# A change to a kernel

A Trainium2 kernel in Tile. Each change is traced through the code before it is run; then its result is given, and at the end why.

## The inputs

From the reference program:

~~~python
kernel_name = 'mk_adj_preln_d2_adj_512_122af1'
def setup_inputs(seed: int = 0):
    np.random.seed(seed)
    _w = jnp.asarray
    def _rec_inputs():
        import jax
        import jax.numpy as jnp
        _gk = jax.random.key(seed)
        x = -0.0002928 + 1 * jax.random.normal(jax.random.fold_in(_gk, 1), (3327, 512), jnp.float32)
        _a = jax.random.bernoulli(jax.random.fold_in(_gk, 2), 0.00480914, (3327, 3327))
        _a = jnp.logical_or(_a, jnp.swapaxes(_a, -1, -2))
        _a = jnp.logical_or(_a, jnp.eye(3327, dtype=bool))
        _af = _a.astype(jnp.float32)
        _af = _af * jax.random.uniform(jax.random.fold_in(_gk, 3), (3327, 3327), jnp.float32, 0.05, 5.41998)
        adj = _af
        return x, adj
    x, adj = _rec_inputs()
    def _L0_gnn_setup():
        import jax, jax.numpy as jnp
        import numpy as np
        N = 8192
        D = 512
        key = jax.random.key(seed)
        ks = jax.random.split(key, 6)
        s = 1.0 / np.sqrt(D)
        return {'x': jax.random.normal(ks[0], (N, D), jnp.float32), 'spatial_encoding': jax.random.normal(ks[1], (N, N), jnp.float32), 'edge_encoding': jax.random.normal(ks[2], (N, N), jnp.float32), 'Wq': jax.random.normal(ks[3], (D, D), jnp.float32) * s, 'bq': jnp.zeros((D,), jnp.float32), 'Wk': jax.random.normal(ks[4], (D, D), jnp.float32) * s, 'bk': jnp.zeros((D,), jnp.float32), 'Wv': jax.random.normal(ks[5], (D, D), jnp.float32) * s, 'bv': jnp.zeros((D,), jnp.float32)}
    _L0_gnn_all = _L0_gnn_setup()
    _L0_gnn_in = {k: v for k, v in _L0_gnn_all.items() if k in ('Wq', 'bq', 'Wk', 'bk', 'Wv', 'bv', )}
    del _L0_gnn_all
    def _L1_gnn_setup():
        import jax, jax.numpy as jnp
        import numpy as np
        N = 4096
        D_IN = 512
        D_OUT = 512
        key = jax.random.key(seed)
        k1, k2, k3 = jax.random.split(key, 3)
        X = jax.random.normal(k1, (N, D_IN), dtype=jnp.float32)
        A = jax.random.uniform(k2, (N, N), dtype=jnp.float32)
        W = jax.random.normal(k3, (D_OUT, D_IN), dtype=jnp.float32) * (1.0 / np.sqrt(D_IN))
        return {'X': X, 'A': A, 'W': W}
    _L1_gnn_all = _L1_gnn_setup()
    _L1_gnn_in = {k: v for k, v in _L1_gnn_all.items() if k in ('W', )}
    del _L1_gnn_all
    return {
        "x": x,
        "adj": adj,
        "L0_gnn_Wq": _L0_gnn_in["Wq"],
        "L0_gnn_bq": _L0_gnn_in["bq"],
        "L0_gnn_Wk": _L0_gnn_in["Wk"],
        "L0_gnn_bk": _L0_gnn_in["bk"],
        "L0_gnn_Wv": _L0_gnn_in["Wv"],
        "L0_gnn_bv": _L0_gnn_in["bv"],
        "L1_gnn_W": _L1_gnn_in["W"],
    }
~~~

## The kernel

This version passes the check below. Parts that the changes do not touch are left out, as marked.

~~~python
import itertools
import math
from contextlib import ExitStack, contextmanager
import concourse.bass as bass
import concourse.tile as tile
from concourse import mybir
from concourse.masks import make_identity
from concourse._compat import with_exitstack
F32 = mybir.dt.float32
AF = mybir.ActivationFunctionType
ALU = mybir.AluOpType
AX = mybir.AxisListType
P = 128
# ... lines 14 to 17 left out
ORDER = ("p5", "p1", "p6", "p7", "p2", "p3", "p4")
B_OF = {"p1": "B11", "p2": "B21", "p3": "B22", "p4": "T4", "p5": "T1", "p6": "T2", "p7": "T3"}
A_OF = {"p1": "A11", "p2": "A12", "p3": "S4", "p4": "A22", "p5": "S1", "p6": "S2", "p7": "S3"}
SUMS = ("S3", "S1", "S2", "S4")
HALF = 13
# ... lines 23 to 25 left out
H = tuple(n * P for n in HT)
Q = tuple(n * P // 2 for n in HT)
ROW = tuple(STRIPS[s] + y * HT[s] + k for y in range(2) for s in range(2) for k in range(HT[s]))
@with_exitstack
def graph_layers_kernel(
    ctx: ExitStack,
    tc: tile.TileContext,
    x: bass.AP,
    adjT: bass.AP,
    wq: bass.AP,
    wk: bass.AP,
    wvT: bass.AP,
    bq: bass.AP,
    bv: bass.AP,
    w1T: bass.AP,
    out: bass.AP,
    bad: bass.AP,
):
    nc = tc.nc
    N = out.shape[0]
    NP, D = x.shape
    DC = D // P
    NT = NP // P
    scale = 1.0 / math.sqrt(D)
    E = D // 2
    def pieces(n):
        m = n - n % 16
        return [(0, m), (m, n)] if m and m < n else [(0, n)]
    def store(dst, src, n, queue=nc.gpsimd):
        for a, z in pieces(n):
            queue.dma_start(dst[a:z], src[a:z])
    arena = ctx.enter_context(tc.tile_pool(name="arena", bufs=1))
    banks = ctx.enter_context(tc.tile_pool(name="banks", bufs=1, space=bass.MemoryType.PSUM))
    def large(k, shape, name):
        return arena.tile(shape, F32, name=name, tag=f"large{k}")
    def mid(k, shape, name):
        return arena.tile(shape, F32, name=name, tag=f"mid{k}")
    def half(k, shape, name):
        return arena.tile(shape, F32, name=name, tag=f"half{k}")
    def bank(k, name):
        return banks.tile([P, BW], F32, name=name, tag=f"bank{k}")
    def ring(*slots):
        turn = itertools.cycle(slots)
        def take(shape, name):
            kind, k = next(turn)
            return kind(k, shape, name)
        return take
    @contextmanager
    def in_order(*engines):
        traced = nc.cur_bb.bb.instructions
        before = traced[-1]
        yield
        begin = next(k for k in reversed(range(len(traced))) if traced[k] is before) + 1
        last = {}
        for ins in traced[begin:]:
            if ins.engine in engines:
                if ins.engine in last:
                    tc.add_manual_dep(ins, last[ins.engine].name,
                                      mybir.DependencyInfo(mybir.DependencyClass.NoSync, mybir.DependencyReason.DATA),
                                      reason="in_order")
                last[ins.engine] = ins
    const = ctx.enter_context(tc.tile_pool(name="const", bufs=1))
    dram = ctx.enter_context(tc.tile_pool(name="dram", bufs=1, space=bass.MemoryType.DRAM))
    small = ctx.enter_context(tc.tile_pool(name="small", bufs=4))
    ident = const.tile([P, P], F32, name="ident")
    make_identity(nc, ident)
    mhalf = const.tile([P, 1], F32, name="mhalf")
    nc.vector.memset(mhalf, -0.5)
    ones = const.tile([P, 1], F32, name="ones")
    nc.vector.memset(ones, 1.0)
    pad = const.tile([P, 1], F32, name="pad")
    nc.vector.memset(pad, 0.0)
    if N < NP:
        nc.gpsimd.affine_select(pad, pad, pattern=[[0, 1]], compare_op=ALU.is_gt, fill=-1000.0,
                                base=N - (NT - 1) * P, channel_multiplier=-1)
    padding = const.tile([P, 1], F32, name="padding")
    nc.vector.tensor_scalar(padding, pad, -1e-3, None, op0=ALU.mult)
    bq_sb = const.tile([P, DC], F32, name="bq_sb")
    tot = const.tile([P, NT], F32, name="tot")
    E_AT = {"A12": 0, "A22": 1, "A11": 2, "S1": 3, "S3": 4, "S2": 5, "S4": 6}
    qd = dram.tile([P, DC, NP], F32, name="qd")
    pd = [[dram.tile([P, len(E_AT), H[s]], F32, name=f"p{s}_{t}") for t in range(HALF)] for s in range(2)]
    sumd = [[dram.tile([P, len(SUMS), H[s]], F32, name=f"sum{s}_{t}") for t in range(HALF)] for s in range(2)]
    totd = dram.tile([1, NP], F32, name="totd")
    x1d = [dram.tile([P, D], F32, name=f"x1d{i}") for i in range(NT)]
# ... lines 111 to 119 stand in the diff
        yield nc.vector.tensor_add(b[5], b[3], b[4])
        yield nc.vector.tensor_sub(b[6], b[1], b[3])
        yield nc.vector.tensor_sub(b[7], b[2], b[5])
    def diagonal(a, r0, c0):
        lo, hi = max(r0, c0), min(r0 + P, c0 + a.shape[-1])
        return (slice(lo - c0, hi - c0), ident[:, lo - r0 : hi - r0]) if lo < hi else None
    def norm(src):
        st = small.tile([P, 6], F32, name="st")
        nc.vector.bn_stats(st, src)
        mv = small.tile([P, 2], F32, name="mv")
        nc.vector.bn_aggr(mv, st)
        ve = small.tile([P, 1], F32, name="ve")
        nc.vector.tensor_scalar(ve, mv[:, 1:2], EPS, None, op0=ALU.add)
        rstd = small.tile([P, 1], F32, name="rstd")
        nc.gpsimd.tensor_tensor(rstd, ve, mhalf, op=ALU.pow)
        def bias():
            nb = small.tile([P, 1], F32, name="nb")
            nc.vector.scalar_tensor_tensor(nb, mv[:, 0:1], -1.0, rstd, op0=ALU.mult, op1=ALU.mult)
            return nb
        return rstd, bias
    PACKS = ((0, 4), (4, 3), (7, 3), (10, 3))
    TURN = (1, 2, 0, 3)
    A = {"m1": 0, "p2": 1, "p4": 2, "p5": 3, "p6": 4, "p7": 5, "p3": 6}
    B = {"m1": 0, "p2": 2, "p3": 3, "p5": 4, "p6": 5, "p7": 6, "p4": 7}
    hp = [large(k, [P, 7, 2, n * P], f"hp{k}") for k, (_, n) in enumerate(PACKS)]
    def h_of(t, product, c):
        k = next(k for k, (a, n) in enumerate(PACKS) if a <= t < a + n)
        o = (t - PACKS[k][0]) * P
        return hp[k][:, A[product], c, o : o + P]
    def psum_ring(*ks):
        turn = itertools.cycle(ks)
        return lambda name: bank(next(turn), name)
    x_bank, y_bank, z_bank, tp_bank = psum_ring(0, 1), psum_ring(2, 3), psum_ring(4, 5), psum_ring(6, 7)
    class Chain:
        before = None
        def __init__(self, product, first, more, last):
            X, Y, Z = x_bank("X"), y_bank("Y"), z_bank("Z")
            product(Y, "m1", True)
            first(0, Y, -1)
            product(Z, "p5", True)
            first(3, Z, -1)
            product(X, "p2", True)
            more(0, X)
            product(Y, "p6", False)
            first(1, Y, -1)
            Chain.finish()
            product(Z, "p3", False)
            more(1, Z)
            product(Y, "p7", False)
            more(3, Y)
            def rest():
                product(Y, "p4", False)
                first(2, Y, 1)
                last()
            Chain.before = rest
        @staticmethod
        def finish():
            if Chain.before:
                Chain.before()
            Chain.before = None
    x_ring = ring(*((mid, k) for k in range(6, 15)), (half, 13), (half, 14))
    n_ring = ring(*((mid, k) for k in range(4)))
    def load_x(i, queue=nc.sync):
        xt = x_ring([P, D], "xt")
        queue.dma_start(xt, x[ROW[i] * P : (ROW[i] + 1) * P])
        return xt
    order = [(k, t + y * HALF) for k in TURN for t in range(PACKS[k][0], sum(PACKS[k])) for y in range(2)]
    def blocks(slots, name):
        return [b[:, k] for b in (half(j, [P, 2, 2, E], name) for j in slots) for k in range(2)]
    w_q, w_k = ([half(k, [P, 2, D], name) for k in slots] for name, slots in (("wq", (0, 1)), ("wk", (2, 3))))
    first = {}
    for c in range(DC):
        for w, src, queue in ((w_q, wq, nc.sync), (w_k, wk, nc.scalar)):
            queue.dma_start(w[c // 2][:, c % 2], src[c * P : (c + 1) * P])
        if c > 0:
            for (_, i), queue in zip(order[2 * c - 2 : 2 * c], (nc.sync, nc.scalar)):
                first[i] = load_x(i, queue)
    nc.sync.dma_start(bq_sb, bq)
    M = blocks(range(4, 8), "M")
    u = const.tile([P, DC], F32, name="u")
# ... lines 200 to 202 left out
    for _ in range(8):
# ... lines 204 to 209 left out
    for r in range(DC):
        for z in range(2):
            turned = -scale if r < 2 and z == 0 else scale
            nc.scalar.mul(M[2 * (r // 2) + z][:, r % 2], ps[r][:, z * E : (z + 1) * E], turned)
    nc.vector.scalar_tensor_tensor(M[4], M[0], -1.0, M[1], op0=ALU.mult, op1=ALU.subtract)
    for _ in four_differences(M, 1):
        pass
    def h_transposed(k):
        a, n = PACKS[k]
        for _, i in (o for o in order if o[0] == k):
            xt = first.pop(i) if i in first else load_x(i)
# ... lines 221 to 266 left out
    for k, then in itertools.zip_longest(TURN, TURN[1:]):
        if then is not None:
# ... lines 269 to 285 left out
    def more_queries(n, qt):
        wd = Q[groups[n][0]]
        qt += [half(k, [P, 2, Q[0]], "qt")[:, :, :wd] for k in q_slots[n % 2][4:]]
        for _ in four_differences(qt):
            yield
        nc.scalar.mul(qt[0], qt[0], -1.0)
        yield
# ... lines 293 to 300 left out
    class Pair:
# ... lines 302 to 306 left out
        def to(self, dst):
            return dst[self.s][self.t][:, :, self.c : self.c + self.wd]
        def sum_of_adjacency(self, m):
# ... lines 310 to 313 left out
            parts = ((0, 0), (0, 1)) if m == 0 else ((1, 1), (0, 1))
            nc.vector.tensor_add(o, *(g[k][:, y] for k, y in parts))
            for k, y in parts:
# ... lines 317 to 319 left out
            if m == 1:
                nc.gpsimd.dma_start(self.to(sumd)[:, 0:2], self.o)
        def multiply(self, qt):
# ... lines 323 to 328 left out
            def first(n, ps, sign):
                nc.vector.scalar_tensor_tensor(a[n], a[n], 2.0, ps[:, :wd], op0=ALU.mult,
                                               op1=ALU.add if sign > 0 else ALU.subtract)
                if n == 2:
                    nc.scalar.activation(g[1], g[1], AF.Exp, **({"bias": pad} if self.t == HALF - 1 else {}))
                    nc.gpsimd.dma_start(self.to(pd)[:, 0:2], g[1])
# ... lines 335 to 344 left out
        def s1(self):
            s1 = self.g[0][:, 1]
            nc.vector.tensor_add(s1, s1, self.g[1][:, 1])
            nc.gpsimd.dma_start(self.to(pd)[:, 2:4], self.g[0])
        def s2(self):
            nc.vector.tensor_add(self.e[:, 1], self.g[0][:, 0], self.g[0][:, 1])
            nc.gpsimd.dma_start(self.to(pd)[:, 4:6], self.e)
        def s4(self):
            self.last = fours[:, self.t % 2, : self.wd]
            nc.vector.tensor_add(self.last, self.e[:, 1], self.g[1][:, 0])
            nc.gpsimd.dma_start(self.to(pd)[:, 6], self.last)
# ... lines 356 to 363 left out
        def total(self, m, own=None):
            if self.t < HALF - 1:
                return
            acc, ps = Pair.acc, own or tp_bank("tot")
# ... lines 368 to 377 left out
    steps = [(n, t) for n in range(len(groups)) for t in range(HALF)]
    def fetch(k):
        if k < len(steps):
            pairs[k] = Pair(*steps[k])
    def beside_of(k):
        def on(j, what, *args):
            if 0 <= j < len(steps):
                getattr(pairs[j], what)(*args)
        def difference():
            if k < len(steps) and steps[k][1] >= 6:
# ... lines 388 to 398 left out
    for _ in more_queries(0, coming):
        pass
# ... lines 401 to 404 left out
    more_of = iter(())
    with in_order(*(e.engine for e in (nc.vector, nc.tensor, nc.gpsimd, nc.sync))):
        for k, (n, t) in enumerate(steps):
# ... lines 408 to 415 left out
        k = len(steps)
        beside = beside_of(k)
        for what in beside[:2]:
            what()
        Chain.finish()
        for what in (*beside[5:], *beside_of(k + 1)[:2]):
            what()
# ... lines 423 to 426 left out
    steps_of_scores = steps
    ROLE = {"p1": 0, "p6": 2, "p7": 4, "p5": 6, "p2": 7, "p3": 1, "p4": 5, "p8": 3}
    def seven():
        return {r: bank(ROLE[r], r) for r in ("p6", "p7", "p5", "p2", "p3", "p4", "p1")}
    verdict = []
    def judge():
# ... lines 433 to 447 left out
        verdict.append(ps)
    def judged():
        ps, one = verdict[0], small.tile([1, 4], F32, name="one")
        nc.vector.reduce_sum(one[:, 0:1], ps[:1, :NT], axis=AX.X)
        nc.vector.tensor_reduce(one[:, 1:2], ps[:1, P : 2 * P], axis=AX.X, op=ALU.max)
        nc.vector.tensor_reduce(one[:, 2:3], ps[:1, 2 * P : 3 * P], axis=AX.X, op=ALU.min)
        nc.vector.scalar_tensor_tensor(one[:, 3:4], one[:, 2:3], RATIO, one[:, 1:2], op0=ALU.mult, op1=ALU.is_ge)
        nc.vector.scalar_tensor_tensor(one[:, 3:4], one[:, 0:1], NT * P - 0.5, one[:, 3:4], op0=ALU.is_ge, op1=ALU.mult)
        nc.vector.tensor_scalar(bad, one[:, 3:4], 0.5, None, op0=ALU.is_lt)
# ... lines 457 to 467 left out
    def prepare():
        wv_w1.append(weights(wvT))
        bvs.append(half(11, [P, D], "bv_sb"))
        nc.sync.dma_start(bvs[0], bass.AP(tensor=bv.tensor, offset=bv.offset, ap=[[0, P], [1, D]]))
        LD = adjT.shape[1]
# ... lines 473 to 481 left out
    def other_weights():
        b11, b21, b22, t1, t2, t3 = blocks((11, 12, 13), "w1")
        b12, t4 = (mid(k, [P, 2, E], "w1") for k in (10, 11))
        W.extend((b11, b12, b21, b22, t1, t2, t3, t4))
        for z in range(2):
            for y in range(2):
                block = w1T[z * E : (z + 1) * E, y * E : (y + 1) * E]
                nc.sync.dma_start(W[2 * z + y], block.rearrange("(c p) e -> p c e", p=P))
        differences.append(four_differences(W))
    def difference():
        next(differences[0])
    def turn_sign():
        nc.scalar.mul(W[0], W[0], -1.0)
    nsd = const.tile([P, NT], F32, name="nsd")
    parts = {}
    def view(k, j):
        if k not in parts:
            n = PACKS[k][1]
            parts[k] = large(k, [P, n, 4, Q[0]], f"part{k}")
        return parts[k][:, j]
    def turns(*views):
        turn = itertools.cycle(views)
        return lambda: view(*next(turn))
    a_ring = turns((0, 0), (0, 1), (0, 2), (0, 3), (1, 0))
    o_ring3 = turns((1, 1), (1, 2), (2, 0))
    b_ring = ring(*((half, k) for k in (0, 1, 2, 3, 8, 9, 10)))
    r_ring = ring(*((half, k) for k in (4, 5, 6, 7)))
    cts = {}
    def set_up():
        free = [view(k, j)[:, 2 * m : 2 * m + 2] for k, j in ((2, 2), (3, 0), (3, 1), (3, 2)) for m in range(2)]
        free = [f.rearrange("p a w -> p (a w)") for f in free] + [mid(k, [P, H[0]], f"ct{k}") for k in range(10)]
        for s in range(2):
            cts[s] = [[free.pop()[:, : H[s]] for d in range(DC)] for y in range(2)]
        cts["to"] = [free.pop() for k in range(2)]
    spare = [(mid, k) for k in range(10, 15)]
    job_ring = ring(*spare[2:], (half, 14))
    x_slots = [lambda k=k: view(2, 1).rearrange("p a w -> p (a w)")[:, k * D : (k + 1) * D] for k in range(3)]
    x_slots = itertools.cycle([*x_slots, lambda: mid(10, [P, D], "xt")])
    h_ring = ring((mid, 11))
    ts_slots = [lambda k=k: view(2, 1).rearrange("p a w -> p (a w)")[:, k * D : (k + 1) * D] for k in range(3)]
    ts_slots = itertools.cycle([*ts_slots, *(lambda k=k: mid(k, [P, D], "ts") for k in range(12, 15))])
    xr_ring = ring(*spare[:3], (half, 14))
    out_ring = ring((half, 12), (half, 13), *spare[3:])
    xr_last = ring(*((half, k) for k in (4, 5, 6)))
    out_last = ring((half, 12), (half, 13), *spare[2:], (half, 14))
    def left(g, s, what, t):
        js = [HALF - 1] if t is None else [t, t + PAIRS]
        a = a_ring().rearrange("p a w -> p (a w)")[:, : len(js) * H[s]].rearrange("p (k w) -> p k w", k=len(js))
        diagonals = []
        for k, j in enumerate(js):
            if g == 0:
                nc.sync.dma_start(a[:, k], pd[s][j][:, E_AT[what], :])
                continue
            if what in SUMS:
                nc.sync.dma_start(a[:, k], sumd[s][j][:, SUMS.index(what), :])
                continue
            y, z = int(what[1]) - 1, int(what[2]) - 1
            r0, c0 = ROW[z * HALF + j] * P, STRIPS[s] * P + y * H[s]
            nc.sync.dma_start(a[:, k], adjT[r0 : r0 + P, c0 : c0 + H[s]])
            d = diagonal(a[:, k], r0, c0)
            if d:
                diagonals.append((a[:, k, d[0]], d[1]))
        return a.rearrange("p k (y w) -> p k y w", y=2), diagonals
    class Right:
        def __init__(self, g, r, t):
            self.g, self.r = g, r
            self.its = (HALF - 1,) if t is None else (t, t + PAIRS)
            self.n = len(self.its)
            self.t2 = t2d[g][PAIRS if t is None else t]
        def rows(self, dst, h, z):
            for k, i in enumerate(self.its):
                src = rowd[self.g][ROW[h * HALF + i]]
                nc.sync.dma_start(dst[:, k], src if z is None else src[:, z * E : (z + 1) * E])
        def load(self):
            n, r = self.n, self.r
            self.b = b_ring([P, 8, P], "b")
            self.own = self.b[:, 0 : 2 * n].rearrange("p (k z) e -> p k (z e)", k=n)
            if r in ("p5", "p6"):
                self.two = r_ring([P, 2, D], "rows")[:, :n]
                self.rows(self.two, 0, None)
            if r in ("p7", "p4"):
                self.one = r_ring([P, 2, E], "rows")[:, :n]
                if r == "p7":
                    self.rows(self.one, 1, 1)
                else:
                    nc.sync.dma_start(self.one, self.t2[:, 0 : 2 * n].rearrange("p (k z) e -> p k (z e)", k=n))
            if r != "p5":
                self.rows(self.own, *{"p1": (0, 0), "p6": (1, 1), "p7": (0, 1), "p2": (1, 0), "p3": (1, 1), "p4": (1, 0)}[r])
# ... lines 570 to 585 stand in the diff
        def load(self):
# ... lines 587 to 597 stand in the diff
                for k, (y, z) in enumerate(((0, 0), (0, 1), (1, 0), (1, 1))):
                    yield nc.tensor.matmul(ps[("p2", "p3", "p4", "p8")[k]][:, :w], b[:, z], a[:, 0, y],
                                           start=k == 3, stop=True)
                return
            o, first = self.o, [("p1", 0, a[:, 0, 0])]
            seven = [("p6", 5, o[:, 2]), ("p7", 6, o[:, 0]), ("p5", 4, o[:, 1]),
                     ("p2", 2, a[:, 1, 0]), ("p3", 3, o[:, 3]), ("p4", 7, a[:, 1, 1])]
            for r, i, m in seven + first if self.t == 0 else first + seven:
                yield nc.tensor.matmul(ps[r][:, :w], b[:, i], m, start=self.t == 0,
                                       stop=self.t == PAIRS - 1 and r in ("p1", "p5", "p6", "p7"))
    flags = []
    class Gather:
        def __init__(self, r, s, last):
            ct, hw, qw = cts[s], H[s], Q[s]
            def region(y, z):
                return [ct[y][2 * z + k] for k in range(2)]
            self.r, self.last, self.place = r, last, {"p5": (1, 1), "p1": (0, 0)}.get(r)
            self.to = region(*self.place) if self.place else [cts["to"][k][:, :hw] for k in range(2)]
            self.width = qw
            self.spots = ((0, slice(0, qw)), (1, slice(0, qw)), (0, slice(qw, hw)), (1, slice(qw, hw)))
            self.regions = [region(y, z) for y in range(2) for z in range(2)]
        def parts(self, of):
            return [of[k][:, w] for k, w in self.spots]
        def first(self, ps):
            p = {k: ps[k][:, : self.width] for k in ("p1", "p6", "p7", "p5")}
            c11, c12, c21, c22 = self.parts(self.to)
            nc.scalar.copy(c11, p["p1"])
            nc.vector.tensor_sub(c22, p["p6"], c11)
            nc.vector.tensor_add(c21, c22, p["p7"])
            nc.vector.tensor_sub(c12, c22, p["p5"])
            nc.vector.tensor_sub(c22, c21, p["p5"])
            if self.last:
                for o, c, op in zip(self.parts(self.regions[2]), (c11, c12, c21, c22), (ALU.add, ALU.subtract, ALU.add, ALU.add)):
                    nc.vector.tensor_tensor(o, o, c, op=op)
        def rest(self, ps):
            p = {k: ps[k][:, : self.width] for k in ("p2", "p3", "p4", "p8")}
            if self.last:
                flags.append(nc.values_load(bad, min_val=0, max_val=1))
                for o, k in zip(self.parts(self.regions[2]), p):
                    nc.vector.tensor_add(o, o, p[k])
                return
            c11, c12, c21, c22 = self.parts(self.to)
            nc.vector.tensor_add(c11, c11, p["p2"])
            nc.vector.tensor_sub(c12, p["p3"], c12)
            nc.vector.tensor_add(c21, c21, p["p4"])
            nc.vector.tensor_add(c22, c22, p["p8"])
        def settle(self):
# ... lines 645 to 658 stand in the diff
    class Job:
        def __init__(self, k, s, j):
            self.k, self.s, self.j = k, s, j
        def load(self):
            s, j, w = self.s, self.j, H[self.s]
            self.a, self.b = (job_ring([P, H[0]], "job")[:, :w] for _ in range(2))
            r0, c0 = ROW[self.k * HALF + j] * P, STRIPS[s] * P
            nc.sync.dma_start(self.a, sumd[s][j][:, 1 + self.k])
            nc.sync.dma_start(self.b, adjT[r0 : r0 + P, c0 : c0 + w])
            self.d = diagonal(self.b, r0, c0)
        def make(self):
            nc.vector.tensor_add(self.a, self.a, self.b)
            if self.d:
                nc.vector.tensor_add(self.a[:, self.d[0]], self.a[:, self.d[0]], self.d[1])
            nc.gpsimd.dma_start(sumd[self.s][self.j][:, 2 + self.k], self.a)
    def times_weights(i, w):
        s, y, k = where(i)
        ps = bank(ROLE["p8"], "p8")
        for d in range(DC):
            nc.tensor.matmul(ps, cts[s][y][d][:, k * P : (k + 1) * P], w[d], start=d == 0, stop=d == DC - 1)
        return ps
    xts = {}
    def attend_load(i):
        xts[i] = next(x_slots)()
        nc.scalar.dma_start(xts[i], x[i * P : (i + 1) * P])
    def attend(i):
        xt, ps = xts[i], times_weights(i, wv_w1[0])
        nc.vector.scalar_tensor_tensor(xt, ps, rs[:, i : i + 1], xt, op0=ALU.mult, op1=ALU.add)
        nc.vector.tensor_add(xt, xt, bvs[0])
        nc.gpsimd.dma_start(x1d[i], xt)
        normed[i] = norm(xt)
    def attended(i):
        h1 = h_ring([P, D], "h1")
        nc.scalar.activation(h1, xts[i], AF.Relu, bias=normed[i][1](), scale=normed[i][0])
        nc.gpsimd.dma_start(rowd[1][i], h1)
    normed = {}
    PARTS = (("p2", 1, True, 0, 1), ("m1", 0, True, 0, -1), ("p5", 1, False, 3, -1), ("p6", 0, False, 1, -1),
             ("p3", 1, False, 1, 1), ("p7", 0, False, 3, 1), ("p4", 0, False, 2, 1))
    AFTER = ((0, 0), (0, 2), (0, 4), (0, 6), (1, 1), (1, 3), (1, 5))
# ... lines 698 to 712 stand in the diff
                self.ps = bank(ROLE["p8"], "pw").rearrange("p (k e) -> p k e", k=2)
# ... lines 714 to 720 stand in the diff
            if name in ("p2", "p5", "p6", "p4"):
                nc.scalar.mul(to, ps, by)
            else:
                nc.vector.scalar_tensor_tensor(to, ps, by, to, op0=ALU.mult, op1=ALU.add)
            if j == len(PARTS) - 1:
                for i, ts in zip(self.its, self.to):
                    nc.gpsimd.dma_start(rowd[2][i], ts)
    xrs = {}
    def finish_load(i, z=(0, 1)):
        c0, c1 = z[0] * E, (z[-1] + 1) * E
        xrs[i] = xr_ring([P, D], "xr")
        nc.scalar.dma_start(xrs[i][:, c0:c1], x1d[i][:, c0:c1])
    def last_load(i):
        xr = xr_last([P, 2, E], "xr")
        for k in range(2):
            xrs[i + k] = xr[:, k]
            nc.scalar.dma_start(xr[:, k], x1d[i + k][:, 0:E])
    def finish(i, z=(0, 1), spot=None, queue=nc.gpsimd):
        s, y, k = where(i)
        n = min(P, N - i * P)
        c0, c1 = z[0] * E, (z[-1] + 1) * E
        xr = xrs[i]
        pt = bank(ROLE["p8"] if spot is None else spot, "pt")
        for d in range(c0 // P, c1 // P):
            nc.tensor.transpose(pt[:, d * P : (d + 1) * P], cts[s][y][d][:, k * P : (k + 1) * P], ident)
        o = (out_ring if spot is None else out_last)([P, D], "r")
        nc.scalar.activation(o[:, c0:c1], pt[:, c0:c1], AF.Relu, scale=sd[:, i : i + 1])
        nc.vector.tensor_add(o[:, c0:c1], o[:, c0:c1], xr[:, c0:c1])
        store(out[i * P : i * P + n, c0:c1], o[:n, c0:c1], n, queue)
    every = (*range(PAIRS), None)
    rights = {(g, r, t): Right(g, r, t) for g in range(3) for r in ORDER for t in every}
    steps = [Step(g, r, s, t, rights[g, r, t]) for g in range(3) for r in ORDER for s in range(2) for t in every]
# ... lines 753 to 759 stand in the diff
    for g in range(3):
        for n, r in enumerate(ORDER):
            for t, e in enumerate(every):
                k = number_of(g, n, 0, t)
                rh = rights[g, r, e]
                for what, when in ((rh.load, k - 5), (rh.make, k - 3)):
                    if when < 0:
                        early.append(what)
                    else:
                        at(when, what)
    jobs = [Job(k, s, j) for k in range(2) for s in range(2) for j in range(HALF)]
    k0, k1 = number_of(0, 0, 1, 0), number_of(1, 5, 0, 0) - 4
    for n, job in enumerate(jobs):
        k = k0 + n * (k1 - k0) // len(jobs)
        at(k, job.load)
        at(k + 2, job.make)
    def rows(g, k, i, *z):
        if g == 0:
            at(k - 2, attend_load, i)
            at(k, attend, i)
            at(k + 1, attended, i)
        else:
            at(k - 1, finish_load, i, *z)
            at(k, finish, i, *z)
    k = number_of(0, 5, 1, 2)
    for i in ROW:
        if steps[k].t is None:
# ... lines 787 to 799 stand in the diff
    within = {}
    for (n, s, t), its in {
        (5, 1, 2): (0,), (5, 1, 3): (1,), (5, 1, 4): (2,), (5, 1, 5): (3,),
        (6, 0, 0): (4,), (6, 0, 1): (5,), (6, 0, 2): (6, 17), (6, 0, 3): (14, 18), (6, 0, 4): (15, 19), (6, 0, 5): (16,),
        (6, 1, 2): (7, 8), (6, 1, 3): (9, 10), (6, 1, 4): (11, 12), (6, 1, 5): (None, 13),
    }.items():
        for i, when in zip(its, (between, within)):
            if i is not None:
                k = number_of(2, n, s, t)
                at(k - 1, finish_load, i)
                when.setdefault(k, []).append((finish, (i,)))
    for t, i in enumerate(range(20, NT)):
        rows(2, number_of(2, 4, 0, t), i, (1,))
    for n, i in enumerate(range(20, NT, 2)):
        at(number_of(2, 6, 1, 2) + n, last_load, i)
    for k, what in ((1, totals), (2, prepare), (6, prepared), (8, judge), (9, judged)):
        at(k, what)
    k = number_of(1, 4, 0, 0)
    at(k, other_weights)
    for n in range(4):
        at(k + 3 + n, difference)
    at(k + 8, turn_sign)
# ... lines 822 to 831 stand in the diff
            steps[k + 3].load()
        if step.t == 0:
            banks_of.update(seven())
        if not cts:
# ... lines 836 to 846 stand in the diff
            if j == 4 and t == PAIRS - 1 and gatherer.last:
# ... lines 848 to 867 stand in the diff
        for n, i in enumerate(range(20, NT)):
            finish(i, (0,), (0, 2, 4, 6, 7, 1)[n], (nc.gpsimd, nc.sync)[n % 2])
    return flags[0]
@with_exitstack
def general_kernel(
    ctx: ExitStack,
    tc: tile.TileContext,
    x: bass.AP,
    adj: bass.AP,
    adjT: bass.AP,
    wq: bass.AP,
    wk: bass.AP,
    wvT: bass.AP,
    bq: bass.AP,
    bv: bass.AP,
    w1T: bass.AP,
    out: bass.AP,
):
    nc = tc.nc
    N, D = x.shape
    DC = D // P
    NT = (N + P - 1) // P
    NB = (N + BW - 1) // BW
    TB = BW // P
    scale = 1.0 / math.sqrt(D)
    def rows(i):
        return min(P, N - i * P)
    def width(b):
        return min(BW, N - b * BW)
    def tiles_of(b):
        return range(b * TB, min(NT, (b + 1) * TB))
    def pieces(n):
        m = n - n % 16
        return [(0, m), (m, n)] if m and m < n else [(0, n)]
    def load(dst, src, n):
        for a, z in pieces(n):
            nc.sync.dma_start(dst[a:z], src[a:z])
    def store(dst, src, n):
        for a, z in pieces(n):
            nc.gpsimd.dma_start(dst[a:z], src[a:z])
    const = ctx.enter_context(tc.tile_pool(name="const", bufs=1))
    held = ctx.enter_context(tc.tile_pool(name="held", bufs=1))
    work = ctx.enter_context(tc.tile_pool(name="work", bufs=2))
    psum = ctx.enter_context(tc.tile_pool(name="psum", bufs=2, space=bass.MemoryType.PSUM))
    dram = ctx.enter_context(tc.tile_pool(name="dram", bufs=1, space=bass.MemoryType.DRAM))
    ident = const.tile([P, P], F32, name="ident")
    make_identity(nc, ident)
    mhalf = const.tile([P, 1], F32, name="mhalf")
    nc.vector.memset(mhalf, -0.5)
    bq_sb = const.tile([P, DC], F32, name="bq_sb")
    nc.sync.dma_start(bq_sb, bq)
    qh = [held.tile([P, DC, TB * P if b < NB - 1 else len(tiles_of(b)) * P], F32, name=f"qh{b}")
          for b in range(NB)]
    def h1(i):
        b, t = divmod(i, TB)
        return qh[b][: rows(i), :, t * P : (t + 1) * P]
    x1d = [dram.tile([rows(i), D], F32, name=f"x1d{i}") for i in range(NT)]
    def layernorm(dst, src, n):
        st = work.tile([P, 6], F32, name="st")
        nc.vector.bn_stats(st[:n], src)
        mv = work.tile([P, 2], F32, name="mv")
        nc.vector.bn_aggr(mv[:n], st[:n])
        ve = work.tile([P, 1], F32, name="ve")
        nc.vector.tensor_scalar(ve[:n], mv[:n, 1:2], EPS, None, op0=ALU.add)
        rstd = work.tile([P, 1], F32, name="rstd")
        nc.gpsimd.tensor_tensor(rstd[:n], ve[:n], mhalf[:n], op=ALU.pow)
        nc.vector.tensor_scalar(dst, src, mv[:n, 0:1], rstd[:n], op0=ALU.subtract, op1=ALU.mult)
    with tc.tile_pool(name="kv", bufs=1) as kv:
        hT = [kv.tile([P, DC, width(b)], F32, name=f"hT{b}") for b in range(NB)]
        v = [kv.tile([P, D], F32, name=f"v{i}") for i in range(NT)]
        with tc.tile_pool(name="proj", bufs=1) as proj:
            def load_x(i):
                xt = proj.tile([P, D], F32, name="xt", bufs=4)
                load(xt, x[i * P : i * P + rows(i)], rows(i))
                return xt
            first = [load_x(i) for i in tiles_of(0)]
            w = {}
            def weight(nm, src, tag):
                w[nm] = proj.tile([P, DC, D], F32, name=f"w{nm}", tag=tag)
                nc.sync.dma_start(w[nm], src.rearrange("(c p) o -> p c o", p=P))
# ... lines 948 to 1000 left out
        S = {}
        def scores(i):
# ... lines 1003 to 1006 left out
            for c in range(NB):
                wd = width(c)
                s = sp.tile([P, BW], F32, name="s")
                load(s[:n, :wd], adj[i * P : i * P + n, c * BW : c * BW + wd], n)
                ch.append(s)
            xt = work.tile([P, D], F32, name="xr")
            load(xt[:n], x[i * P : i * P + n], n)
# ... lines 1014 to 1023 left out
            sums = work.tile([P, NB], F32, name="sums")
            for c in range(NB):
                wd = width(c)
                nc.scalar.activation(ch[c][:n, :wd], ch[c][:n, :wd], AF.Exp, bias=nmx[:n],
                                     accum_out=sums[:n, c : c + 1])
            tot = work.tile([P, 1], F32, name="tot")
            nc.vector.reduce_sum(tot[:n], sums[:n], axis=AX.X)
# ... lines 1031 to 1047 left out
        def attend(i):
            n = rows(i)
            _, xt, rs = S[i]
# ... lines 1051 to 1071 left out
    with tc.tile_pool(name="conv", bufs=1) as conv:
# ... lines 1073 to 1077 left out
        def chunk(j, b, diagonal):
            m, wd = rows(j), width(b)
            a = conv.tile([P, BW], F32, name="a", bufs=12)
            load(a[:m, :wd], adjT[j * P : j * P + m, b * BW : b * BW + wd], m)
# ... lines 1082 to 1099 left out
        waiting = None
        for b in range(NB):
            wd = width(b)
            acc = [psum.tile([P, BW], F32, name="mm", bufs=4) for _ in range(DC)]
            for j in range(NT):
# ... lines 1105 to 1109 left out
                if j == 1 and waiting:
                    temp(*waiting)
# ... lines 1112 to 1115 left out
            waiting = b, axt
        for b in range(NB):
            its = tiles_of(b)
            acc = [psum.tile([P, D], F32, name="mm", bufs=4) for _ in its]
            res = []
            for i in its:
                xr = conv.tile([P, D], F32, name="x1", bufs=8)
                load(xr, x1d[i], rows(i))
                res.append(xr)
            for j in range(NT):
                m = rows(j)
                a = chunk(j, b, False)
                for t, i in enumerate(its):
# ... lines 1129 to 1131 left out
                if j == 1 and waiting:
                    temp(*waiting)
                    waiting = None
            for t, i in enumerate(its):
# ... lines 1136 to 1140 left out
def kernel(x, adj, L0_gnn_Wq, L0_gnn_bq, L0_gnn_Wk, L0_gnn_bk, L0_gnn_Wv, L0_gnn_bv, L1_gnn_W):
    import numpy as np
    import concourse.bacc as bacc
    from concourse.bass_utils import run_bass_kernel_spmd
    def plain(a):
        return np.ascontiguousarray(np.asarray(a))
    def padded(a):
        a = np.asarray(a)
        n = -(-a.shape[0] // P) * P
        t = np.zeros((n, a.shape[1] if a.shape[1] % P == 0 else n), a.dtype)
        t[: a.shape[0], : a.shape[1]] = a
# ... lines 1152 to 1168 left out
    args, arrays = [], {}
    for name, a in ins.items():
        arrays[f"in_{name}_dram"] = a
        args.append(nc.dram_tensor(f"in_{name}_dram", a.shape, mybir.dt.from_np(a.dtype), kind="ExternalInput").ap())
    out = nc.dram_tensor("out_dram", x.shape, F32, kind="ExternalOutput").ap()
    with tile.TileContext(nc) as tc:
        with tc.tile_pool(name="flag", bufs=1) as flag:
            bad = flag.tile([1, 1], mybir.dt.int32, name="bad")
            x_in, adj_in, *rest = args
            with tc.If(graph_layers_kernel(tc, x_in, *rest, out, bad) > 0):
                general_kernel(tc, x_in[: x.shape[0]], adj_in, *rest, out)
    r = run_bass_kernel_spmd(nc, [arrays], core_ids=[0])
    return r.results[0]["out_dram"]
~~~

## The check

Each version is built for the chip and then run in the instruction-level simulator with its race detector on. The run must end, and the outputs must be finite and agree with the reference within bounds. A version can fail by a data race, a semaphore race, a deadlock, NaN or inf, wrong values, a read of memory that it has not written, or a refusal by the build. The simulator fills memory that was never written with NaN and refuses most reads of bytes that still belong to an earlier tile. Tile gives a tile its slot at its first write; tiles of one tag take their slots in the order in which the code first writes them, while other ready work may be reordered; a deadlock over slots is found when the kernel is built. The race detector takes semaphore waits and drains, with what follows from them, as order. Queue order serves between TensorE's matmuls and transposes, except in the row-tile case below; on another engine it does not order a compute instruction's write after an earlier compute instruction's read, whatever the distance. It also counts as data races, when nothing orders them, two engines on one PSUM bank and 32-partition quadrant, reads included; two matmuls from different row tiles of one tiling mode into one bank and quadrant; and two Pool instructions in which different Q7 cores both read or both write the same 16 partitions, the cores being counted from each operand's start partition. A wait on an engine's compute instruction covers its earlier compute instructions. Most reads of SBUF or PSUM bytes last written under another tensor's name are refused, padding included.

## Change 1, to the kernel above

~~~diff
--- before.py
+++ after.py
@@ -111,9 +111,9 @@
     rowd = [[dram.tile([P, D], F32, name=f"row{g}_{i}") for i in range(NT)] for g in range(3)]
     t2d = [[dram.tile([P, 4, P], F32, name=f"t2{g}_{t}") for t in range(PAIRS + 1)] for g in range(3)]
     def four_sums(o, g):
-        nc.vector.tensor_add(o[:, 0:2], g[:, 0:4:3], g[:, 1:2].to_broadcast([P, 2, g.shape[-1]]))
-        nc.vector.tensor_add(o[:, 2], o[:, 1], g[:, 0])
-        nc.vector.tensor_add(o[:, 3], o[:, 2], g[:, 2])
+        yield nc.vector.tensor_add(o[:, 0:2], g[:, 0:4:3], g[:, 1:2].to_broadcast([P, 2, g.shape[-1]]))
+        yield nc.vector.tensor_add(o[:, 2], o[:, 1], g[:, 0])
+        yield nc.vector.tensor_add(o[:, 3], o[:, 2], g[:, 2])
     def four_differences(b, first=0):
         if first == 0:
             yield nc.vector.tensor_sub(b[4], b[0], b[1])
@@ -570,16 +570,15 @@
         def make(self):
             own, r = self.own, self.r
             if r == "p5":
-                nc.vector.tensor_sub(own, self.two[:, :, 0:E], self.two[:, :, E:D])
+                yield nc.vector.tensor_sub(own, self.two[:, :, 0:E], self.two[:, :, E:D])
             if r == "p6":
-                nc.vector.tensor_add(own, own, self.two[:, :, 0:E])
-                nc.vector.tensor_sub(own, own, self.two[:, :, E:D])
+                yield nc.vector.tensor_add(own, own, self.two[:, :, 0:E])
+                yield nc.vector.tensor_sub(own, own, self.two[:, :, E:D])
                 nc.gpsimd.dma_start(self.t2[:, 0 : 2 * self.n], self.b[:, 0 : 2 * self.n])
             if r in ("p7", "p4"):
-                nc.vector.tensor_sub(own, own, self.one)
+                yield nc.vector.tensor_sub(own, own, self.one)
             if self.n == 2:
-                for _ in four_differences([self.b[:, k] for k in range(8)]):
-                    pass
+                yield from four_differences([self.b[:, k] for k in range(8)])
     class Step:
         def __init__(self, g, r, s, t, right):
             self.g, self.r, self.s, self.t, self.right = g, r, s, t, right
@@ -587,11 +586,11 @@
             self.a, self.diagonals = left(self.g, self.s, A_OF[self.r], self.t)
         def sums(self):
             for a, d in self.diagonals:
-                nc.vector.tensor_add(a, a, d)
+                yield nc.vector.tensor_add(a, a, d)
             if self.t is None:
                 return
             self.o = o_ring3()[:, :, : Q[self.s]]
-            four_sums(self.o, self.a.rearrange("p k y w -> p (k y) w"))
+            yield from four_sums(self.o, self.a.rearrange("p k y w -> p (k y) w"))
         def multiply(self, ps):
             a, b, w = self.a, self.right.b, Q[self.s]
             if self.t is None:
@@ -645,14 +644,14 @@
             r11, r12, r21, r22 = self.regions
             for k, to in enumerate(self.to):
                 if self.r == "p6":
-                    nc.vector.tensor_sub(r12[k], to, r11[k])
+                    yield nc.vector.tensor_sub(r12[k], to, r11[k])
                 elif self.r == "p7":
-                    nc.vector.tensor_add(r21[k], to, r12[k])
-                    nc.vector.tensor_sub(r12[k], r22[k], r12[k])
-                    nc.vector.tensor_sub(r22[k], r21[k], r22[k])
+                    yield nc.vector.tensor_add(r21[k], to, r12[k])
+                    yield nc.vector.tensor_sub(r12[k], r22[k], r12[k])
+                    yield nc.vector.tensor_sub(r22[k], r21[k], r22[k])
                 elif not self.place and not self.last:
                     t = {"p2": r11, "p3": r12, "p4": r21}[self.r]
-                    nc.vector.tensor_add(t[k], t[k], to)
+                    yield nc.vector.tensor_add(t[k], t[k], to)
     def where(i):
         s = int(i >= STRIPS[1])
         return (s, *divmod(i - STRIPS[s], HT[s]))
@@ -698,15 +697,15 @@
     class Temp:
         def __init__(self, *its):
             self.its = its
+        def blocks(self):
+            return [[cts[s][y][2 * z + c][:, k * P : (k + 1) * P] for c in range(2)]
+                    for s, y, k in map(where, self.its) for z in range(2)]
         def sums(self):
-            a11, a12, a21, a22 = self.blocks = [
-                [cts[s][y][2 * z + c][:, k * P : (k + 1) * P] for c in range(2)]
-                for s, y, k in map(where, self.its) for z in range(2)
-            ]
+            a11, a12, a21, a22 = self.blocks()
             self.o = half(14, [P, 4, 2, P], "rows")
             for k, x, y in ((1, a21, a22), (2, None, a11), (3, None, a12), (0, a11, a21)):
                 for c in range(2):
-                    nc.vector.tensor_add(self.o[:, k, c], self.o[:, {2: 1, 3: 2}[k], c] if x is None else x[c], y[c])
+                    yield nc.vector.tensor_add(self.o[:, k, c], self.o[:, {2: 1, 3: 2}[k], c] if x is None else x[c], y[c])
         def product(self, j):
             name, h, new, n, sign = PARTS[j]
             if j == 0:
@@ -714,7 +713,7 @@
                 self.to = [next(ts_slots)() for _ in self.its]
             left, ps = {"m1": 0, "p2": 1, "p4": 3}.get(name), self.ps[:, h]
             for c in range(2):
-                a = self.o[:, {"p7": 0, "p5": 1, "p6": 2, "p3": 3}[name], c] if left is None else self.blocks[left][c]
+                a = self.o[:, {"p7": 0, "p5": 1, "p6": 2, "p3": 3}[name], c] if left is None else self.blocks()[left][c]
                 nc.tensor.matmul(ps, a, W[B[name]][:, c], start=new and c == 0, stop=c == 1, skip_group_check=True)
             i = self.its[n // 2]
             to, by = self.to[n // 2][:, n % 2 * E : (n % 2 + 1) * E], (sd if sign > 0 else nsd)[:, i : i + 1]
@@ -753,7 +752,6 @@
     between = {}
     def number_of(g, r, s, t):
         return ((g * len(ORDER) + r) * 2 + s) * len(every) + t
-    last_of = {}
     def at(k, what, *args):
         between.setdefault(k, []).append((what, args))
     early = []
@@ -787,13 +785,13 @@
             k += 1
         rows(0, k, i)
         k += 1
-    inserted = {}
+    inserted, sums_of = {}, {}
     k = number_of(1, 5, 1, 2)
     for n in range(0, NT, 2):
         if steps[k].t is None:
             k += 1
         w = Temp(*ROW[n : n + 2])
-        last_of[k - 1] = w.sums
+        sums_of[k] = w.sums
         for j, (later, m) in enumerate(AFTER):
             inserted.setdefault((k + later, m), []).append((w, j))
         k += 2
@@ -822,10 +820,24 @@
     for k in range(3):
         steps[k].load()
     for what in early:
-        what()
+        for _ in what() or ():
+            pass
     for k in range(2):
-        steps[k].sums()
+        for _ in steps[k].sums():
+            pass
     banks_of, gathers = {}, {}
+    waiting = []
+    def flow(tasks):
+        for what, args in tasks:
+            yield from what(*args) or (None,)
+    def first_of(parts):
+        while parts:
+            for _ in parts[0]:
+                yield
+            parts.pop(0)
+    def do(part, n=None):
+        for _ in itertools.islice(part, n):
+            pass
     def run(k):
         step = steps[k]
         if k + 3 < len(steps):
@@ -836,11 +848,16 @@
             set_up()
         if step.t is None:
             banks_of["p8"] = bank(ROLE["p1"], "p8")
-        t, sums = step.t, steps[k + 2].sums if k + 2 < len(steps) else tuple
+        t = step.t
+        for what, args in between.get(k, ()):
+            if "load" in what.__name__:
+                what(*args)
         if t == PAIRS - 1:
             gathers[step.r, step.s] = Gather(step.r, step.s, k == len(steps) - 2)
         gatherer = gathers.get((step.r, step.s))
         weighs = any((k, j) in inserted for j in range(7))
+        if k in sums_of and not waiting:
+            do(sums_of.pop(k)())
         for j, _ in enumerate(itertools.chain((None,), step.multiply(banks_of))):
             for w, n in inserted.get((k, j), ()):
                 w.product(n)
@@ -848,20 +865,27 @@
                 gatherer.first(banks_of)
             for what, args in within.get(k, ()) if j == 4 else ():
                 what(*args)
-            if weighs and j == 2:
-                sums()
+            if j == 2 and k in sums_of:
+                sums = sums_of.pop(k)()
+                do(sums, 4)
+                waiting.insert(1, sums)
+            elif weighs and j > 0:
+                do(first_of(waiting), 2)
         if t is None:
+            do(first_of(waiting))
             gatherer.rest(banks_of)
-        if not weighs:
-            sums()
+        added = 2 + (t is None)
+        waiting.append(steps[k + 2].sums() if k + 2 < len(steps) else iter(()))
         if t == PAIRS - 1 and not gatherer.last:
+            do(first_of(waiting))
             gatherer.first(banks_of)
         if t is None:
-            gatherer.settle()
-        for what, args in between.get(k, ()):
-            what(*args)
-        if k in last_of:
-            last_of[k]()
+            waiting.append(gatherer.settle())
+        waiting.append(flow([(what, args) for what, args in between.get(k, ()) if "load" not in what.__name__]))
+        if (k + 1, 0) not in inserted and (k + 1, 1) not in inserted:
+            do(first_of(waiting))
+        while len(waiting) > added:
+            do(waiting.pop(0))
     with in_order(*(e.engine for e in (nc.vector, nc.tensor, nc.gpsimd, nc.scalar, nc.sync))):
         for k in range(len(steps)):
             run(k)
~~~

### Trace

1. Hunks in order.
 - `four_sums` becomes a generator of three DVE adds.
 - `Right.make` and `Step.sums` become generators on `b`, `two`, `one`, `a`, `o`.
 - `Gather.settle` becomes a generator on `cts`.
 - `Temp.blocks` becomes a method; `Temp.sums` becomes a generator on tag `half14`.
 - `last_of` gives way to `sums_of`, keyed k instead of k-1.
 - The driver gains `waiting`, `flow`, `first_of`, `do`. Callables whose name contains "load" move from the end of run k to its start.

2. Is any generator called and dropped? `early` is drained by `for _ in what() or ()`, and the two opening `sums` likewise. In `flow`, `yield from what(*args) or (None,)` groups as `(what(*args) or (None,))`: a generator is truthy, a None result gives one turn. The printed `four_sums` call uses `yield from`. Some Pair lines are left out, so a call there cannot be ruled out, though the printed Pair code forms its sums itself.

3. Does `first_of` lose work? `islice(…, 2)` abandons the outer generator, but `parts[0]` stays in `waiting` and a `for` does not close it. Work after a last yield, such as p6's `t2` DMA, runs on the next resume. Each run ends with a full drain or with `while len(waiting) > added`, which finishes everything older than what this run appended (2 parts, 3 when t is None). So nothing stays longer than one run.

4. Numbers. HALF=13 gives PAIRS=6 (t 0 to 5, then None), 7 steps per strip and 14 per product. The finish table (20..25 finishing z=1 before p3) implies strips of 14 and 12 tiles, HT=(7,6). `Temp` k values: 177, 179; 182, 184, 186; 189, 191, 193; 196, 198, 200; 203, 205.

5. Are a Temp's sums traced before its products? In run k, j=0 is p2 (`blocks()[1]`) and j=2 is m1 (`blocks()[0]`); neither reads `o`, and `blocks()` needs no earlier `sums`. Still at j=2, `do(sums, 4)` makes `o[:,1]` (c=0,1) and `o[:,2]`. At j=4, p5 reads `o[:,1]`; at j=6, p6 reads `o[:,2]`. The other four adds sit at `waiting` index 1, or 0 if it is empty, and are done by the end of run k. In run k+1, j=1 reads `o[:,3]` and j=3 reads `o[:,0]`. All written first.

6. Tag `half14`: the last read of one `o` is p7 at (k+1, 3); the next `o` is created at k+2, j=2. The last job is n=51 at 7+51*157//52=160, made at 162, before 177. `xr_ring` starts at 251. No slot overlap.

7. Does deferring `settle` let a Temp read unsettled `cts`? Settles can stay pending after the None steps 181, 188, 195, 202.
 - 181 (p3, s=1, r12): the Temp at 182 reads ROW[4], ROW[5], both s=0. The one at 184 reads tile 14, after the drain ending 182.
 - 188 (p4, s=0, r21): 189 reads tiles 17, 18. 191 reads tile 7, after the drain ending 189.
 - 195 (p4, s=1): 196 and 198 read s=0; 200 reads tiles 20, 21, after.
 - 202 is p5, with a `place`, so its settle yields nothing.
 
 `cts["to"]` is rewritten only at the next t=5, after `do(first_of(waiting))`.

8. Is `cts` overwritten too early? p5 of group 2 writes region (1,1) at the end of 201 for s=0 and 208 for s=1. The last Temps there end at 199 and 206. The t=5 branch drains before `gatherer.first`.

9. Step operands: `sums` of step k is traced between the end of run k-2 and the end of run k-1, before `multiply` at k. `o_ring3` has three views: step k+3 writes from the end of k+1, after k's matmuls. `a_ring` has five views: step k+5 loads at run k+2. Ring calls are lazy but in step order, since one `sums` finishes before the next.

10. Rights: load at the start of k-5, make in the flow of k-3, finished by the end of k-2 even when carried. `r_ring` has 4 slots; the fourth-next load is at the start of k-1 at the earliest. `b_ring` has 7: reuse loads at k+9, last matmul at k+7.

11. Do the advanced loads read DRAM rows not yet written?
 - Group 1: p5 loads at 93+t want ROW[t] and ROW[t+6]. `attended` writes ROW[6] at 87, ROW[11] at 93, ROW[12] at 94; t=5 loads at 98, None at 99.
 - Group 2: loads at 191+t. ROW[6] is stored in run 185, ROW[8] at 187, ROW[10] at 190 against load 195, ROW[12] at 192 against load 197.
 - `sumd`: S2 is made by about 84 and read by the steps from 123; S4 by 162, read from 165.

 All sources are traced earlier, so Tile's dependencies cover them.

12. Could an advanced load take a slot whose old tile is read later in the trace, which with `in_order` could deadlock?
 - `x_slots` (4): load n+4 is at k_n+2 or later; `attended` n ends in k_n+1.
 - `xr_ring` (4), load order 0,1,2,3,4,5,6,17,14,18,15,19,16,7,8,9,10,11,12,13. Tight cases: 18 loads at start 282 on 5's slot, finished at end 281; 15 at start 283 on 6's, end 282; 16 at 284 on 14's, end 283; 11 at 290 on 7's, end 289; 13 at 291 on 9's, end 290.
 - The first group, 20 to 25, loads at 251+t and finishes at 252+t, well clear.
 - `job_ring`: two slots of four per job, jobs 3 steps apart, make 2 after load; reuse is 6 steps on.
 - `last_load` takes half4 to half6 from 289; the last p4 make is 283.

13. PSUM: `pw` on bank 3 is allocated at (k,0); the previous one is evacuated by (k-1,5). Flow tasks between 177 and 206 are only `make`, so no `attend` or `finish` takes bank 3 mid-loop. The adds keep their SBUF operands and engine; Tile supplies the waits, so interleaving them with matmuls opens no unordered pair.

14. Weighing. No fault found. The riskiest access is p6's read of `o[:,2]` in the run that makes it, closed by `do(sums, 4)` at j=2; next is load 18 over tile 5's slot, closed by the full drain ending run 281. What remains is the left-out lines (another `four_sums` caller, the tasks `totals` and `prepared`). The forecast is a pass.

Verdict before the run: it passes the check (chance of passing: 85 in 100).

### Result

The version passed the check. It also gave the right result on a Trainium2 chip.

## Why change 1 passed

A near version read memory that it had not written, or went out of bounds:

~~~text
RuntimeError: Attempt to read data for sbuf tensor rows_7830 (id: 911) accessed memory that's potentially conflicting with
  - job_7528 (line 64, id: 901)
~~~

From that version to this one:

~~~diff
--- before.py
+++ after.py
@@ -833,5 +833,6 @@
     def first_of(parts):
         while parts:
-            yield from parts[0]
+            for _ in parts[0]:
+                yield
             parts.pop(0)
     def do(part, n=None):
~~~

The edit was most likely to break where part of a generator is run and the rest is left for later. `do(first_of(waiting), 2)` takes two items and drops the outer generator. In this version `first_of` reads `for _ in parts[0]: yield`, so closing the outer generator leaves `parts[0]` suspended in `waiting`. It is resumed later, at the latest by `while len(waiting) > added`.

The near version had `yield from parts[0]`. Closing the outer generator then closes the inner one too, and its remaining adds are never traced.

At run 177, `steps[178].sums()` has three adds. Two are made at j=1 and the third is lost. At j=2 `do(sums, 4)` makes `o[:,1]` and `o[:,2]`. At j=3 two more adds make `o[:,3]`, and the close drops `o[:,0]`.

The message fits. `half(14, [P, 4, 2, P], "rows")` shares its tag with `job_ring`, so unwritten bytes still belong to a `job` tile. The failing read is likely p7's `o[:, 0]` in run 178; the message does not name the part. The closing rule is Python's, read from the code; the ownership rule comes from the message.

The trace in hindsight. The forecast was right. Step 3 decided it: "`parts[0]` stays in `waiting` and a `for` does not close it" is exactly what differs from the near version. Step 5 placed the remaining four adds before p3 and p7 read them, which is where the near version likely failed. Step 14 ranks p6's read of `o[:,2]`, closed by `do(sums, 4)`, as the riskiest access; in the near version the Temp's loss lies in the adds after those four. PAIRS and the strip heights in step 4 are set in left-out lines; the inferred values fit the printed numbers. The pass settles the doubt in step 2 about another `four_sums` caller, and that in step 14 about the left-out tasks.

To carry over. When straight-line tracing code becomes generators run in parts, check what dropping a part-run outer generator does to the inner one: `yield from` closes it and its remaining instructions are never traced, while a `for` with a bare `yield` leaves it resumable as long as something else, here `waiting`, still holds it.
